# A change to a kernel

A Trainium2 kernel in raw Bass. Each change is traced through the code before it is run; then its result is given, and at the end why.

## The inputs

From the reference program:

~~~python
kernel_name = 'mk_prb_d4_jaxref_r8_b40d29'
~~~

The reference program's inputs, by name, type and shape:

~~~text
L0_attn_x: float32 [16, 256, 128]
L0_attn_Wq: float32 [128, 128]
L0_attn_bq: float32 [128]
L0_attn_Wk: float32 [128, 128]
L0_attn_bk: float32 [128]
L0_attn_Wv: float32 [128, 128]
L0_attn_bv: float32 [128]
L0_attn_Wo: float32 [128, 128]
L0_attn_bo: float32 [128]
L0_ffn_weight: float32 [128, 128]
L0_ffn_alpha: float32 [1]
L0_ffn_bias: float32 [128]
L1_attn_norm_scale: float32 [128]
L1_attn_wq: float32 [128, 16, 64]
L1_attn_wk: float32 [128, 16, 64]
L1_attn_wv: float32 [128, 16, 64]
L1_attn_w_out: float32 [16, 64, 128]
L1_attn_b_out: float32 [128]
L1_ffn_gate_w: float32 [128, 8]
L1_ffn_gate_b: float32 [8]
L1_ffn_w1: float32 [8, 128, 512]
L1_ffn_w3: float32 [8, 128, 512]
L1_ffn_w2: float32 [8, 512, 128]
L2_attn_w_qkv: float32 [384, 128]
L2_attn_w_out: float32 [128, 128]
L2_ffn_Wr: float32 [128, 8]
L2_ffn_br: float32 [8]
L2_ffn_ln_g: float32 [128]
L2_ffn_ln_b: float32 [128]
L2_ffn_W1: float32 [8, 128, 512]
L2_ffn_b1: float32 [8, 512]
L2_ffn_W2: float32 [8, 512, 128]
L2_ffn_b2: float32 [8, 128]
L3_attn_W_kv_down: float32 [128, 128]
L3_attn_W_k_up: float32 [128, 128]
L3_attn_W_v_up: float32 [128, 128]
L3_attn_W_q: float32 [128, 128]
L3_attn_W_q_rope: float32 [128, 32]
L3_attn_W_k_rope: float32 [128, 32]
L3_attn_W_o: float32 [128, 128]
L3_ffn_gate_w: float32 [128, 8]
L3_ffn_gate_b: float32 [8]
L3_ffn_w1: float32 [8, 128, 512]
L3_ffn_b1: float32 [8, 512]
L3_ffn_w2: float32 [8, 512, 128]
L3_ffn_b2: float32 [8, 128]
L3_ffn_ws1: float32 [128, 512]
L3_ffn_bs1: float32 [512]
L3_ffn_ws2: float32 [512, 128]
L3_ffn_bs2: float32 [128]
~~~

## The kernel

This version passes the check below. Parts that the changes do not touch are left out, as marked.

~~~python
from contextlib import ExitStack
import numpy as np
import concourse.bass as bass
from concourse import mybir
ALU = mybir.AluOpType
ACT = mybir.ActivationFunctionType
AX = mybir.AxisListType
F32 = mybir.dt.float32
BF16 = mybir.dt.bfloat16
HALF = mybir.dt.float16
I32 = mybir.dt.int32
P = 128
SEQ = 256
CHUNK = 512
TILES = CHUNK // P
TOKENS = 16 * SEQ
ALL = TOKENS // P
NCH = TOKENS // CHUNK
HEADS = 16
UNITS = 2 * HEADS
E = 8
FB = 4
PIECES = E * FB
# ... lines 24 to 27 left out
LINE = 384
# ... lines 29 to 31 left out
LN_EPS = 1e-5
RMS_EPS = 1e-6
# ... lines 34 to 37 left out
SLOTS = 256
TOP = {1: 2, 2: 1, 3: 2}
SLOT_TILES = {l: (k * TOKENS + E * (SLOTS - 1)) // SLOTS for l, k in TOP.items()}
# ... lines 41 to 45 left out
VECTORS = ["L0_attn_bq", "L0_attn_bk", "L0_attn_bv", "L0_attn_bo", "L0_ffn_bias", "L1_attn_norm_scale",
           "L1_attn_b_out", "L2_ffn_ln_g", "L2_ffn_ln_b", "L3_ffn_bs2"]
COL = {name: 2 * PIECES + FB + n for n, name in enumerate(VECTORS)}
ROWS = 2 * PIECES + FB + len(VECTORS)
# ... lines 50 to 54 left out
        self.sem, self.per, self.base, total = sem, per, {}, 0
        for stage, steps in STAGES.items():
# ... lines 57 to 60 left out
    def wait(self, eng, stage, i, k=0):
        assert 0 <= k < self.per[stage], (stage, k)
        eng.wait_ge(self.sem, self.value(stage, i, k))
class Chain:
    def __init__(self, eng, event, stage, i):
        self.eng, self.event, self.stage, self.i, self.k = eng, event, stage, i, 0
    def link(self, ins):
        ins.then_inc(self.event.sem, 1)
        self.event.wait(self.eng, self.stage, self.i, self.k)
        self.k += 1
    def last(self, ins):
        ins.then_inc(self.event.sem, 1)
        self.k += 1
    def settle(self):
        self.event.wait(self.eng, self.stage, self.i, self.k - 1)
    def close(self):
        assert self.k == self.event.per[self.stage], (self.stage, self.k)
# ... lines 78 to 92 left out
def build_program(nc, A, out):
    ctx = ExitStack()
    with ctx:
# ... lines 96 to 99 left out
        def sem(name):
            return ctx.enter_context(nc.semaphore(name))
# ... lines 102 to 108 left out
        head_rows = nc.dram_tensor("head_rows", [2, HEADS, 3, 8, CHUNK], HALF).ap()
        x = sb("x", [P, ALL, P])
        xd = sb("xd", [P, ALL, ROW])
        load2 = sb("load2", [P, FB * E * P])
        ident = sb("ident", [P, P])
        ident16 = sb("ident16", [P, P], BF16)
        mask16 = sb("mask16", [P, P], BF16)
        before = sb("before", [P, P])
# ... lines 117 to 125 left out
        cols = sb("cols", [P, ROWS])
        bias0 = sb("bias0", [P, 1])
        ones = sb("ones", [P, P])
        pow_half = sb("pow_half", [P, ALL])
# ... lines 130 to 135 left out
        wm = sb("wm", [P, 2, 3, PIECES * P], HALF)
        wm2 = sb("wm2", [P, 2, 2, PIECES * P], HALF)
        experts = {1: wm, 2: wm2, 3: wm}
        region = sb("region", [P, 4096])
        w1 = wm2[:, :, 0, :]
# ... lines 141 to 153 left out
        stats, mv4 = stats8[:, :, 0:6], stats8[:, :, 6:8]
        mv = sb("mv", [P, ALL, 2])
        rstd = sb("rstd", [P, 4, ALL])
# ... lines 157 to 164 left out
        xnT = sb("xnT", [P, CHUNK])
        v1 = sb("v1", [P, TILES, HEADS * HD1])
        qT = sb("qT", [P, 4, CHUNK])
        kT = sb("kT", [P, 2, CHUNK])
        tmp = sb("tmp", [P, 2, CHUNK])
        prob = sb("prob", [P, 3, CHUNK])
        probT = sb("probT", [P, 2, CHUNK])
# ... lines 172 to 179 left out
        oT = sb("oT", [P, 2, CHUNK])
        yT = tmp[:, 1, :]
        xn = tmp[:, 0, :].rearrange("p (t d) -> p t d", t=TILES)
        w0 = qT[:, 2, :].rearrange("p (n d) -> p n d", n=4)
        w0f = kT[:, 1, 0:P]
# ... lines 185 to 194 left out
        flat1 = v1[:, :, :].rearrange("p t c -> p (t c)")
# ... lines 196 to 225 left out
        for layer, free in ((2, wm), (3, wm2)):
# ... lines 227 to 249 left out
        xd_flat = xd[:, :, :].rearrange("p t c -> p (t c)")[:, 0:PIECES * P]
        acc = bank("acc")
        misc = bank("misc")
        mo = [bank("mo0"), bank("mo1")]
        pt = bank("pt")
        ob = bank("ob")
        duo = ctx.enter_context(nc.psum_tensor("duo", [P, 2, CHUNK], F32))
        trio = [mo[0], mo[1], pt]
# ... lines 258 to 264 stand in the diff
        y_out = sem("y_out")
        blank_sent = sem("blank_sent")
        rows_sent = [sem(f"rows{n}_sent") for n in range(4)]
# ... lines 268 to 270 left out
        setup_pe = sem("setup_pe")
        setup_v = sem("setup_v")
        setup_a = sem("setup_a")
# ... lines 274 to 281 stand in the diff
        stack_in = [sem(f"stack{g}_in") for g in range(4)]
        nm_in = [sem("nm0_in"), sem("nm1_in")]
        done = {name: sem(f"{name}_stages") for name in ("pe", "act", "dve", "pool")}
        passed_v = sem("passed_v")
        passed_g = sem("passed_g")
        ln_stats = event("ln_stats", N0=9, L0=9, C1=9, C2=9)
        rstd_made = sem("rstd_made")
        xn_made = event("xn_made", L0=4, R=8, A1=4)
        xn_turned = event("xn_turned", L0=1, R=1, A1=1)
        xT_made = event("xT_made", L0=1, R=1, A1=1)
        proj_full = event("proj_full", L0=4, A2=3, A3=8)
        proj_read_a = event("proj_read_a", L0=4, A2=2, A3=3)
        proj_read_v = event("proj_read_v", L0=2, A2=3, A3=13)
# ... lines 295 to 328 left out
        acc_full = event("acc_full", L0=1, A=1)
        yT_made = event("yT_made", L0=1)
        y_turned = event("y_turned", L0=1)
        x_made = event("x_made", L0=1, A=1, C=1)
# ... lines 333 to 351 left out
        def parity_tiles(layer, b):
            return sum((SLOT_TILES[l] + 1 - b) // 2 for l in TOP if l < layer)
        def results_sent(eng, layer, b, tiles):
            count = tiles * 32 + 32 * parity_tiles(layer, b)
            if not (isinstance(count, int) and count == 0):
                eng.wait_ge(y_sent[b], count)
# ... lines 358 to 366 stand in the diff
            if k < 0:
                i, k = i - 1, k + per
            elif k >= per:
# ... lines 370 to 415 left out
        def _(sp):
            def load(dst, src, s):
                sp.dma_start(dst, src).then_inc(s, 16)
            def load_up(dst, src, s):
                load(dst.rearrange("p (e f) -> p e f", e=E), src.rearrange("e d f -> d e f"), s)
            def load_down(dst, src, s):
# ... lines 422 to 428 stand in the diff
            load(rows[ROW_B1_3:ROW_B1_3 + PIECES, :], A["L3_ffn_b1"].rearrange("e (b p) -> (e b) p", p=P), const_in)
            load(rows[ROW_BS1:ROW_BS1 + FB, :], A["L3_ffn_bs1"].rearrange("(b p) -> b p", p=P), const_in)
            for name in VECTORS:
                load(rows[COL[name]:COL[name] + 1, :], A[name].rearrange("(a p) -> a p", a=1), const_in)
            for n, name in enumerate(("L1_ffn_gate_b", "L2_ffn_br", "L3_ffn_gate_b")):
                load(rb[:, n, :], A[name].rearrange("(a p) -> a p", a=1).broadcast_to([P, E]), const_in)
            for n, name in enumerate(("L1_ffn_gate_w", "L2_ffn_Wr", "L3_ffn_gate_w")):
                load(wr[:, n, :], A[name], const_in)
            for n, name in enumerate(("L2_ffn_b2", "L3_ffn_b2")):
                load(b2_32[:, n, :], A[name], const_in)
            load(tern[:, 0, :], A["L0_ffn_weight"], att_in[0])
            load(alpha, A["L0_ffn_alpha"].rearrange("(a p) -> a p", a=1).broadcast_to([P, 1]), att_in[0])
            for n, name in enumerate(("Wq", "Wk", "Wv", "Wo")):
# ... lines 442 to 450 stand in the diff
            load(region[:, W1Q:W1Q + 1024], A["L1_attn_wq"].rearrange("d h e -> d (h e)"), att_in[1])
            load(region[:, W1K:W1K + 1024], A["L1_attn_wk"].rearrange("d h e -> d (h e)"), att_in[1])
# ... lines 453 to 458 stand in the diff
                for t in range(4):
                    n = len(range(t, SLOT_TILES[l] * SLOTS // P, 4))
                    sp.dma_start(dst[:, t:SLOT_TILES[l] * SLOTS // P:4, :],
                                 blank[:, t:t + 1, :].broadcast_to([P, n, ROW])).then_inc(blank_sent, 16)
            def feed_attention(layer):
# ... lines 464 to 470 left out
                def put_rows(n, kind):
# ... lines 472 to 474 left out
                    proj_read_v.wait(sp, stage, n, low_made[kind])
                    for b, plane in enumerate(planes[kind]):
                        sp.dma_start(head_rows[kind][:, b, :, :], parts[:, plane, :]).then_inc(rows_put[kind], 16)
                def load_heads(n, g, kind):
                    if n:
                        s_full.wait(sp, stage, n - 1, 8 * g + 7)
                    if layer == 3:
                        proj_read_v.wait(sp, stage, n, rope_made[kind])
# ... lines 483 to 486 left out
                    own = head_rows[kind][4 * g:4 * g + 4]
                    if layer == 3:
                        sp.dma_start((head_q[3], head_k3)[kind][g][HEAD0:HEAD0 + OWN_ROWS, :, :],
                                     own.rearrange("j b e c -> (b e) j c")).then_inc(stack_in[g], 16)
# ... lines 491 to 493 left out
                    else:
                        for j in range(4):
                            sp.dma_start(head_q[2][g][OWN_ROWS * j:OWN_ROWS * (j + 1), j, :],
                                         own[j].rearrange("b e c -> (b e) c")).then_inc(stack_in[g], 16)
                def send_rows(i, e):
                    g, b = e // 2, e % 2
                    nm_turned.wait(sp, stage, i, e)
                    own = slice(SEQ * b, SEQ * (b + 1))
# ... lines 502 to 517 left out
                for i in range(NCH):
                    more = i < NCH - 1
# ... lines 520 to 542 left out
            def feed_combine(layer):
# ... lines 544 to 546 left out
                def step(c, half, b, first):
                    if not first:
                        x_made.wait(sp, f"C{layer}", c - 2)
# ... lines 550 to 573 left out
            for c in range(NCH):
                x_made.wait(sp, "C3", c)
                sp.dma_start(y_dst[c], x[:, TILES * c:TILES * (c + 1), :]).then_inc(y_out, 16)
            sp.wait_ge(y_out, 16 * NCH)
        @block.gpsimd
# ... lines 579 to 605 stand in the diff
                    in_=xd[:, t, :], in_offset=None).then_inc(rows_sent[layer], 16)
            def attention(layer):
                stage = f"A{layer}"
                stage_closed(pool, f"T{layer}")
# ... lines 610 to 635 left out
            def send_results(layer):
                def step(s, half, b, first):
# ... lines 638 to 640 left out
                    for t in range(2):
                        pool.indirect_dma_start(
                            out=results[layer],
                            out_offset=bass.IndirectOffsetOnAxis(ap=dest_no[:, 2 * b + t:2 * b + t + 1], axis=0),
# ... lines 645 to 653 stand in the diff
                pool.sem_inc(done["pool"], 1)
                if layer == 2:
                    pool.wait_ge(att_in[3], 16 * N_ATT[3])
                    for n, w in ((0, w3qr), (2, w3kr)):
                        for r in range(4):
                            pool.tensor_copy(rope_w[:, n, r, :], w)
                            pool.tensor_copy(rope_w[:, n + 1, r, 0:16], w[:, 16:32])
                            last = pool.tensor_copy(rope_w[:, n + 1, r, 16:32], w[:, 0:16])
                    last.then_inc(w3_prep, 1)
# ... lines 663 to 666 left out
        def _(act):
            def copy(dst, src):
                return act.activation(dst, src, ACT.Copy)
            act.wait_ge(att_in[0], 16 * N_ATT[0])
            act.activation(tern[:, 1, :], tern[:, 0, :], ACT.Abs, accum_out=tsum[:, 0:1]).then_inc(setup_a, 1)
            act.wait_ge(setup_pe, 1)
            copy(cols[:, :], misc[:, 0:ROWS]).then_inc(setup_a, 1)
            act.wait_ge(setup_pe, 2)
            copy(tsum[:, 1:2], misc[:, 0:1]).then_inc(setup_a, 1)
            act.wait_ge(setup_pe, 3)
            copy(w2t[:, :, :], mo[0][:, :].rearrange("p (n i) -> p n i", n=4)).then_inc(setup_a, 1)
            act.wait_ge(setup_pe, 4)
            copy(w0f, misc[:, 0:P]).then_inc(setup_a, 1)
            act.wait_ge(setup_a, 5)
            def split(layer):
# ... lines 682 to 711 stand in the diff
                    sh_down.wait(act, "S3", c - 1, n)
                act.activation(shared_h[:, n, :], shared_up_bank[n][:, :], ACT.Gelu,
                               bias=cols[:, ROW_BS1 + n:ROW_BS1 + n + 1]).then_inc(sh_act.sem, 1)
            def router(layer):
                stage = f"R{layer}"
                def turned_chunk(i, first):
                    xn_turned.wait(act, stage, i)
                    if layer == 1 and not first:
                        lg_full.wait(act, stage, i - 1)
                    copy(turned_rows_of(layer, i), pt[:, :]).then_inc(xT_made.sem, 1)
# ... lines 722 to 734 left out
                if layer == 2:
                    route.wait(act, "T2", 0, 5)
                    act.activation(lg[:, 4, :, :], lg[:, 3, :, :], ACT.Exp).then_inc(route_exp.sem, 1)
                else:
                    route.wait(act, f"T{layer}", 0, 11)
                    act.activation(sc[:, 3, :], sc[:, 2, :], ACT.Exp).then_inc(route_exp.sem, 1)
                act.sem_inc(done["act"], 1)
            def experts_act(layer):
                stage = f"M{layer}"
                last = SLOT_TILES[layer] - 1
                def turned_rows(s, b):
                    xg_turned.wait(act, stage, s)
                    src = pt[:, SLOTS * b:SLOTS * (b + 1)]
                    if layer == 2:
                        ins = act.activation(x32[:, b, :], src, ACT.Identity,
                                             scale=cols[:, COL["L2_ffn_ln_g"]:COL["L2_ffn_ln_g"] + 1],
                                             bias=cols[:, COL["L2_ffn_ln_b"]:COL["L2_ffn_ln_b"] + 1])
# ... lines 752 to 763 left out
                def step(s, half, b, first):
# ... lines 765 to 768 left out
                    for h in range(2):
# ... lines 770 to 774 left out
                        else:
                            if not first:
                                hl_made.wait(act, stage, s - 2, h)
                            for f in range(2):
                                at = (ROW_B1_2 if layer == 2 else ROW_B1_3) + 2 * h + f
                                ins = act.activation(hids[b][:, h, SLOTS * f:SLOTS * (f + 1)],
                                                     sco[h][:, SLOTS * f:SLOTS * (f + 1)],
                                                     ACT.Relu if layer == 2 else ACT.Gelu,
                                                     bias=cols[:, bass.ds(e * FB + at, 1)])
# ... lines 784 to 815 left out
            def attention(layer):
# ... lines 817 to 820 left out
                def high(i, n, at, src, scale):
# ... lines 822 to 848 left out
                def exps(i, p, h):
# ... lines 850 to 852 left out
                    src = trio[(2 * p + h) % 3][:, 0:LINE]
                    own = slice(LINE * h, LINE * (h + 1))
# ... lines 855 to 888 left out
            def x_high(i, parity):
                xn_turned.wait(act, "A1", i)
                act.activation(x16[parity][:, 0, :], ob[:, :], ACT.Identity,
                               scale=cols[:, COL["L1_attn_norm_scale"]:COL["L1_attn_norm_scale"] + 1])\
# ... lines 893 to 960 left out
        def _(pe):
            def mm(dst, lhsT, rhs, start, stop):
                return pe.matmul(dst, lhsT, rhs, start=start, stop=stop)
# ... lines 964 to 968 left out
            pe.transpose(misc[:, 0:ROWS], rows[:, :], ident[0:ROWS, 0:ROWS]).then_inc(setup_pe, 1)
            pe.wait_ge(setup_a, 2)
            pe.wait_ge(setup_v, 1)
            mm(misc[:, 0:1], ones[:, :], tsum[:, 0:1], True, True).then_inc(setup_pe, 1)
            pe.wait_ge(att_in[0], 16 * N_ATT[0])
# ... lines 974 to 977 left out
            pe.transpose(misc[:, 0:P], tern[:, 2, :], ident[:, :]).then_inc(setup_pe, 1)
            pe.wait_ge(setup_a, 5)
            def tile_of(layer, i, t):
# ... lines 981 to 993 stand in the diff
            def shared_up(c, n):
                if c:
                    sh_act.wait(pe, "S3", c - 1, n)
                mm(shared_up_bank[n][:, :], ws1[:, n * P:(n + 1) * P], turned_rows_of(3, c), True, True)\
# ... lines 998 to 1010 left out
            def router(layer):
                stage = f"R{layer}"
                stage_closed(pe, ORDER[ORDER.index(stage) - 1])
                if layer == 3:
                    pe.wait_ge(att_in[3], 16 * N_ATT[3])
# ... lines 1016 to 1021 left out
                def turn_chunk(i, first):
                    xn_made.wait(pe, stage, i, 7)
                    if not first:
                        xT_made.wait(pe, stage, i - 1)
                    for t in range(TILES):
                        ins = pe.transpose(pt[:, t * P:(t + 1) * P], xn[:, t, :], ident[:, :])
                    ins.then_inc(xn_turned.sem, 1)
                def logits(i):
                    xT_made.wait(pe, stage, i)
# ... lines 1031 to 1059 left out
            def experts_pe(layer):
                stage = f"M{layer}"
                w = experts[layer]
                last = SLOT_TILES[layer] - 1
# ... lines 1064 to 1089 left out
                def down(s, b, h, e, start):
# ... lines 1091 to 1094 left out
                    for t in range(2):
                        y = dst[:, P * t:P * (t + 1)]
                        if h == 0 and layer > 1:
                            for hl in range(2):
                                mm(y, pick16[:, bass.ds(e * P, P)], b2[:, layer - 2, hl, :], t == 0 and hl == 0, False)
                        for f in range(2):
                            at = (2 * h + f) * P
                            ins = mm3(y, lambda hl: hb[:, h, hl, SLOTS * f + P * t:SLOTS * f + P * (t + 1)],
                                      lambda hl: w[:, hl, DOWN[layer], bass.ds(e * (FB * P) + at, P)],
# ... lines 1104 to 1110 stand in the diff
                    start = isinstance(s, int) and s == 0
                    e_next = None
                    for h in range(2):
# ... lines 1114 to 1134 left out
            def attention(layer):
                stage = f"A{layer}"
                if layer == 3:
                    pe.wait_ge(w3_prep, 1)
                    pe.wait_ge(att_in[3], 16 * N_ATT[3])
                pe.wait_ge(v_ones2, 2 * (layer - 1))
                after = kept[layer]
                def project(dst, w, src):
                    mm(dst[:, :], w, src, True, True).then_inc(proj_full.sem, 1)
                def rope(dst, n, src):
                    project(dst, rope_w[:, n, :, :].rearrange("p r c -> p (r c)"), src)
                def values(i, dst, w, src):
                    for t in range(TILES):
                        ins = mm(dst[:, t * P:(t + 1) * P], src(t), w, t == 0, t == TILES - 1)
                    ins.then_inc(proj_full.sem, 1)
# ... lines 1150 to 1256 left out
                def out_proj(i):
                    oT_made.wait(pe, stage, i)
                    if layer == 2 and i < NCH - 2:
                        proj_read_v.wait(pe, stage, i + 2, 2)
# ... lines 1261 to 1263 left out
                    ins.then_inc(acc_full.sem, 1)
# ... lines 1265 to 1291 left out
                for p in range(-LEAD[layer], 0):
                    at = rows_ahead(layer, p, True)
                    if at:
                        turn_maxima(*at)
# ... lines 1296 to 1315 stand in the diff
            def turn_x1(i):
                xn_made.wait(pe, "A1", i, 3)
                for t in range(TILES):
                    ins = pe.transpose(ob[:, t * P:(t + 1) * P], xn[:, t, :], ident[:, :])
                ins.then_inc(xn_turned.sem, 1)
            def q_proj(i, j, parity):
# ... lines 1322 to 1324 left out
                mm3(misc[:, :], w1_block(W1Q, j), lambda hl: x16[parity][:, hl, :], True, True).then_inc(q_full.sem, 1)
            def k_proj(i, j, parity):
                step1(oT_made, pe, i, j - 3)
                mm3(ob[:, :], w1_block(W1K, j), lambda hl: x16[parity][:, hl, :], True, True).then_inc(k_full.sem, 1)
# ... lines 1329 to 1459 left out
            for c in range(EARLY, NCH):
                for n in range(FB):
                    shared_down(c, n)
                    if c < NCH - 1:
# ... lines 1464 to 1470 stand in the diff
            dve.tensor_scalar(tsum[:, 3:4], tsum[:, 1:2], -0.7 / (P * P), None, ALU.mult).then_inc(setup_v, 1)
            dve.wait_ge(setup_v, 3)
            dve.tensor_scalar(tern[:, 1, :], tern[:, 0, :], tsum[:, 3:4], alpha, ALU.is_lt, ALU.mult)\
                .then_inc(setup_v, 1)
            dve.tensor_scalar(tern[:, 2, :], tern[:, 0, :], tsum[:, 2:3], alpha, ALU.is_gt, ALU.mult)\
                .then_inc(setup_v, 1)
            dve.wait_ge(setup_v, 5)
            dve.tensor_tensor(tern[:, 2, :], tern[:, 2, :], tern[:, 1, :], ALU.subtract).then_inc(setup_v, 1)
            dve.tensor_tensor(bias0[:, :], cols[:, COL["L0_attn_bo"]:COL["L0_attn_bo"] + 1],
                              cols[:, COL["L0_ffn_bias"]:COL["L0_ffn_bias"] + 1], ALU.add).then_inc(setup_v, 1)
            dve.tensor_copy(ident16[:, :], ident[:, :]).then_inc(setup_v, 1)
# ... lines 1482 to 1485 left out
            dve.tensor_tensor(b2[:, :, 1, :], b2_32, b2[:, :, 0, :], ALU.subtract).then_inc(setup_v, 1)
            dve.wait_ge(setup_v, 12)
            def split(layer):
                for n, (src, kind) in enumerate(split_from(layer)):
                    made = SPLITS[layer] - len(split_from(layer)) + n + 1
                    dve.wait_ge(hi_made, made)
# ... lines 1492 to 1509 stand in the diff
                    dve.tensor_scalar(dst(tile, t), x[:, bass.ds(tile, 1), :].rearrange("p a d -> p (a d)"),
                                      mv[:, bass.ds(tile, 1), 0:1].rearrange("p a d -> p (a d)"),
                                      rstd[:, slot, bass.ds(tile, 1)],
# ... lines 1513 to 1525 stand in the diff
                return a.rearrange("p (o e) -> p o e", o=1).broadcast_to([P, n, m])
            def best(ch, src, onehot, top, first, rank):
                ch.link(dve.tensor_reduce(top, src, AX.X, ALU.max))
                ch.link(dve.tensor_tensor(first, src, along(top), ALU.is_equal))
                ch.link(dve.tensor_tensor(first, first, across(rank_w[:, :]), ALU.mult))
                ch.link(dve.tensor_reduce(rank, first, AX.X, ALU.max))
                ch.link(dve.tensor_tensor(onehot, first, along(rank), ALU.is_equal))
            def add_shared(c):
                sh_down.wait(dve, "S3", c, FB - 1)
                dst = x[:, TILES * c:TILES * (c + 1), :]
                dve.tensor_tensor(dst, dst, shared_out[c % 2][:, :].rearrange("p (t d) -> p t d", t=TILES), ALU.add)\
                    .then_inc(sh_added.sem, 1)
# ... lines 1538 to 1544 stand in the diff
                        xn_turned.wait(dve, stage, i - 1)
                        dve.sem_inc(passed_v, 1)
                    normalise(stage, i, to_xn, 1, 4)
                both_norms(0, True)
                with dve.Fori(0, NCH - 1) as i:
                    both_norms(i + 1, False)
                lg_full.wait(dve, stage, NCH - 1)
                dve.tensor_tensor(lg[:, 0, :, :], misc[:, 0:ALL * E].rearrange("p (t e) -> p t e", t=ALL),
                                  across(rb[:, layer - 1, :]), ALU.add).then_inc(lg_made.sem, 1)
                lg_made.wait(dve, f"T{layer}", 0)
                xn_made.wait(dve, stage, NCH - 1, 7)
# ... lines 1556 to 1623 left out
            def experts_dve(layer):
                stage = f"M{layer}"
                last = SLOT_TILES[layer] - 1
                def rows_low(s, b, first):
                    xh_made.wait(dve, stage, s)
                    src = pt[:, SLOTS * b:SLOTS * (b + 1)]
                    if layer == 2:
                        if not first:
                            up_full.wait(dve, stage, s - 2, 1)
                        src = x32[:, b, :]
# ... lines 1634 to 1693 left out
            def combine(layer):
# ... lines 1695 to 1697 left out
                def step(c, half, b, first):
                    dve.wait_ge(yc_in[b], half * (16 * TOP[layer]) + (16 * TOP[layer] + before_layer))
                    for j in range(TOP[layer]):
                        for t in range(TILES):
                            tile = c * TILES + t
                            xt = x[:, bass.ds(tile, 1), :].rearrange("p a d -> p (a d)")
                            last = dve.scalar_tensor_tensor(out=xt, in0=qT[:, 2 * b + j, t * P:(t + 1) * P],
# ... lines 1705 to 1726 left out
            def attention(layer):
                stage = f"A{layer}"
                scale = SCALE2 if layer == 2 else SCALE3
# ... lines 1730 to 1754 left out
                def low(i, n, src, by):
# ... lines 1756 to 1809 left out
                def turn_rows(i, e):
# ... lines 1811 to 1814 left out
                    src = misc[0:4, 0:SEQ].rearrange("p (q c) -> p q c", q=2) if layer == 2 else duo[0:4, :, LINE:CHUNK]
# ... lines 1816 to 1834 left out
                def add(event, made, i, k):
# ... lines 1836 to 1861 left out
                for p in range(-LEAD[layer], 0):
                    at = rows_ahead(layer, p, True)
                    if at:
# ... lines 1865 to 1888 stand in the diff
            dve.tensor_copy(ident_h[:, :], ident[:, :]).then_inc(v_ones, 1)
            router(1)
            def x_low(i, parity):
                xT_made.wait(dve, "A1", i)
                col = COL["L1_attn_norm_scale"]
# ... lines 1894 to 1905 left out
            def v_low(i, j):
                v_high.wait(dve, "A1", i, j)
                dve.tensor_tensor(v16[:, j % 2, :, 1, :, 0:HD1], misc[:, :].rearrange("p (t h c) -> p t h c", t=TILES, h=2),
                                  v16[:, j % 2, :, 0, :, 0:HD1], ALU.subtract).then_inc(v_made.sem, 1)
            def maxima(i, p):
# ... lines 1911 to 1915 left out
                dve.scalar_tensor_tensor(
# ... lines 1917 to 1919 left out
                    .broadcast_to([P, 4, P]), op0=ALU.mult, op1=ALU.mult).then_inc(diag_made.sem, 1)
# ... lines 1921 to 1995 left out
def constants():
# ... lines 1997 to 2002 left out
    own = (head[:, None] == np.arange(4)[None, :]).astype(f32)
# ... lines 2004 to 2036 left out
~~~

## The check

Each version is built for the chip and then run in the instruction-level simulator with its race detector on. The run must end, and the outputs must be finite and agree with the reference within bounds. A version can fail by a data race, a semaphore race, a deadlock, NaN or inf, wrong values, a read of memory that it has not written, or a refusal by the build. The simulator fills memory that was never written with NaN and refuses most reads of bytes that still belong to an earlier tile. The race detector takes semaphore waits and drains, with what follows from them, as order. Queue order serves between TensorE's matmuls and transposes, except in the row-tile case below; on another engine it does not order a compute instruction's write after an earlier compute instruction's read, whatever the distance. It also counts as data races, when nothing orders them, two engines on one PSUM bank and 32-partition quadrant, reads included; two matmuls from different row tiles of one tiling mode into one bank and quadrant; and two Pool instructions in which different Q7 cores both read or both write the same 16 partitions, the cores being counted from each operand's start partition. A wait on an engine's compute instruction covers its earlier compute instructions. Most reads of SBUF or PSUM bytes last written under another tensor's name are refused, padding included.

## Change 1, to the kernel above

~~~diff
--- before.py
+++ after.py
@@ -258,7 +258,7 @@
         sco = [duo[:, 0, :], duo[:, 1, :]]
         shared_up_bank = [mo[0], mo[1], ob, sco[0]]
         shared_out = [sco[1], acc]
-        x_in = sem("x_in")
+        x_in = [sem(f"x{n}_in") for n in range(4)]
         const_in = sem("const_in")
         att_in = [sem(f"att{n}_in") for n in range(4)]
         exp_in = [sem(f"exp{n}_in") for n in range(4)]
@@ -274,8 +274,8 @@
         setup_g = sem("setup_g")
         hi_made = sem("hi_made")
         lo_made = sem("lo_made")
-        w1_high = sem("w1_high")
-        w1_low = sem("w1_low")
+        split1_high = sem("split1_high")
+        split1_low = sem("split1_low")
         w3_prep = sem("w3_prep")
         rows_put = [sem("q_rows_put"), sem("k_rows_put")]
         stack_set = sem("stack_set")
@@ -358,9 +358,17 @@
         CHOSEN = {1: 12, 2: 4, 3: 12}
         N_ATT = [8, 5, 0, 10]
         def split_from(layer):
-            return {1: [(load2[:, :], 0), (xd_flat, 1), (flat1, 2)], 2: [(xd_flat, 0), (load2[:, :], 1)],
+            return {2: [(xd_flat, 0), (load2[:, :], 1)],
                     3: [(xd_flat, 0), (load2[:, :], 2)]}[layer]
-        SPLITS = {1: 3, 2: 5, 3: 7}
+        SPLITS = {2: 2, 3: 4}
+        QUARTER = PIECES * P // 4
+        def quarters(dst, src):
+            return [(dst[:, QUARTER * n:QUARTER * (n + 1)], src[:, QUARTER * n:QUARTER * (n + 1)]) for n in range(4)]
+        split1 = [[part for dst, src in ((wm[:, hl, 1, :], xd_flat), (wm[:, hl, 2, :], flat1), (w1[:, hl, :], region[:, :]),
+                                         (wm[:, hl, 0, :], load2[:, :])) for part in quarters(dst, src)]
+                  for hl in range(2)]
+        BESIDE_L0 = {c: range(2 * c - 4, 2 * c - 2) for c in range(2, NCH)}
+        AFTER_L0 = range(12, 16)
         DOWN = {1: 2, 2: 1, 3: 2}
         def at_step(event, eng, stage, i, k):
             per = event.per[stage]
@@ -422,7 +430,8 @@
                 load(dst.rearrange("p (n d) -> p n d", d=P),
                      src.rearrange("e f d -> (e f) d").rearrange("(n p) d -> p n d", p=P), s)
             x_src = A["L0_attn_x"].rearrange("b s d -> (b s) d").rearrange("(c t p) d -> c p t d", p=P, t=TILES)
-            load(x[:, 0:TILES, :], x_src[0], x_in)
+            for c in range(NCH):
+                load(x[:, TILES * c:TILES * (c + 1), :], x_src[c], x_in[c // 2])
             for dst, name in CONSTS:
                 load(dst, A[name], const_in)
             load(rows[ROW_B1_2:ROW_B1_2 + PIECES, :], A["L2_ffn_b1"].rearrange("e (b p) -> (e b) p", p=P), const_in)
@@ -442,9 +451,6 @@
                 load(w0[:, n, :], A["L0_attn_" + name], att_in[0])
             load(w2raw[:, 0:3, :], A["L2_attn_w_qkv"].rearrange("(n p) i -> p n i", p=P), att_in[0])
             load(w2raw[:, 3, :], A["L2_attn_w_out"], att_in[0])
-            for c in range(1, NCH):
-                load(x[:, TILES * c:TILES * (c + 1), :], x_src[c], x_in)
-            load_up(load2[:, :], A["L1_ffn_w1"], exp_in[1])
             load_up(xd_flat, A["L1_ffn_w3"], exp_in[1])
             sp.wait_ge(setup_pe, 3)
             load_down(flat1, A["L1_ffn_w2"], exp_in[1])
@@ -453,6 +459,7 @@
             load(region[:, W1V:W1V + 1024], A["L1_attn_wv"].rearrange("d h e -> d (h e)"), att_in[1])
             load(region[:, W1O:W1O + 1024].rearrange("p (j d) -> p j d", j=8), A["L1_attn_w_out"].rearrange("h e d -> (h e) d").rearrange("(j p) d -> p j d", p=P), att_in[1])
             load(b1_row[0:1, :], A["L1_attn_b_out"].rearrange("(a p) -> a p", a=1), att_in[1])
+            load_up(load2[:, :], A["L1_ffn_w1"], exp_in[1])
             sp.wait_ge(const_in, 16 * N_CONST)
             for l in TOP:
                 dst = slot_rows[l].rearrange("(t p) c -> p t c", p=P)
@@ -579,27 +586,37 @@
         def _(pool):
             pool.memset(pow_half[:, :], -0.5).then_inc(setup_g, 1)
             pool.wait_ge(setup_g, 1)
-            def norms(layer):
-                count = 1 + 2 * layer + (5 if layer > 1 else 0) + (5 if layer > 2 else 0)
+            NORM_OPS = (2, 7, 7, 2)
+            def norm_chunk(layer, c):
+                count = 1 + NCH * sum(NORM_OPS[:layer]) + NORM_OPS[layer] * c
                 def link(ins):
                     nonlocal count
                     ins.then_inc(setup_g, 1)
                     pool.wait_ge(setup_g, count + 1)
                     count += 1
+                own = slice(TILES * c, TILES * (c + 1))
+                var = mv[:, own, 1]
                 before_stage = {0: "N0", 1: "L0", 2: "C1", 3: "C2"}[layer]
-                ln_stats.wait(pool, before_stage, NCH - 1, 8)
-                link(pool.tensor_scalar(rstd[:, 0, :], mv[:, :, 1], LN_EPS, None, ALU.add))
-                last = pool.tensor_tensor(rstd[:, 1, :], rstd[:, 0, :], pow_half[:, :], ALU.pow)
+                ln_stats.wait(pool, before_stage, c, 8)
+                link(pool.tensor_scalar(rstd[:, 0, own], var, LN_EPS, None, ALU.add))
+                last = pool.tensor_tensor(rstd[:, 1, own], rstd[:, 0, own], pow_half[:, own], ALU.pow)
                 if layer in (1, 2):
                     link(last)
-                    link(pool.tensor_tensor(rstd[:, 2, :], rstd[:, 1, :], rstd[:, 1, :], ALU.mult))
-                    link(pool.tensor_tensor(rstd[:, 0, :], rstd[:, 2, :], mv[:, :, 1], ALU.mult))
-                    link(pool.tensor_scalar(rstd[:, 2, :], rstd[:, 0, :], RMS_EPS if layer == 1 else LN_EPS,
+                    link(pool.tensor_tensor(rstd[:, 2, own], rstd[:, 1, own], rstd[:, 1, own], ALU.mult))
+                    link(pool.tensor_tensor(rstd[:, 0, own], rstd[:, 2, own], var, ALU.mult))
+                    link(pool.tensor_scalar(rstd[:, 2, own], rstd[:, 0, own], RMS_EPS if layer == 1 else LN_EPS,
                                             None, ALU.add))
-                    link(pool.tensor_tensor(rstd[:, 0, :], rstd[:, 2, :], pow_half[:, :], ALU.pow))
-                    last = pool.tensor_tensor(rstd[:, 3, :], rstd[:, 1, :], rstd[:, 0, :], ALU.mult)
+                    link(pool.tensor_tensor(rstd[:, 0, own], rstd[:, 2, own], pow_half[:, own], ALU.pow))
+                    last = pool.tensor_tensor(rstd[:, 3, own], rstd[:, 1, own], rstd[:, 0, own], ALU.mult)
                 link(last)
                 pool.sem_inc(rstd_made, 1)
+            def norms(layer):
+                for c in range(NCH):
+                    norm_chunk(layer, c)
+            def split1_piece(n):
+                pool.wait_ge(split1_high, n + 1)
+                (low, src), (high, _) = split1[1][n], split1[0][n]
+                pool.tensor_tensor(low, src, high, ALU.subtract).then_inc(split1_low, 1)
             def send_row_tile(layer, j, t):
                 pool.indirect_dma_start(
                     out=slot_rows[layer], out_offset=bass.IndirectOffsetOnAxis(ap=slot_no[:, j, t:t + 1], axis=0),
@@ -645,9 +662,17 @@
                             in_=y_sb[:, b, t, :], in_offset=None).then_inc(y_sent[b], 16)
                 slot_tiles(pool, layer, step)
             norms(0)
+            for c in range(NCH):
+                for n in BESIDE_L0.get(c, ()):
+                    split1_piece(n)
+                norm_chunk(1, c)
+            pool.wait_ge(split1_low, 12)
             pool.sem_inc(done["pool"], 1)
+            for n in AFTER_L0:
+                split1_piece(n)
             for layer in (1, 2, 3):
-                norms(layer)
+                if layer > 1:
+                    norms(layer)
                 pool.sem_inc(done["pool"], 1)
                 pool.sem_inc(done["pool"], 1)
                 attention(layer)
@@ -682,30 +707,47 @@
                 act.wait_ge(exp_in[layer], 16 * len(split_from(layer)))
                 for src, n in split_from(layer):
                     copy(experts[layer][:, 0, n, :], src).then_inc(hi_made, 1)
-            def turned(stage, i):
-                xn_turned.wait(act, stage, i, 0)
-                copy(xnT[:, :], misc[:, :]).then_inc(xT_made.sem, 1)
-            def finish(stage, i):
-                acc_full.wait(act, stage, i, 0)
+            def split1_piece(n):
+                if n < 12:
+                    if n == 0:
+                        act.wait_ge(exp_in[1], 16 * 2)
+                    if n == 8:
+                        act.wait_ge(att_in[1], 16 * N_ATT[1])
+                elif n == 12:
+                    act.wait_ge(exp_in[1], 16 * 3)
+                copy(*split1[0][n]).then_inc(split1_high, 1)
+            def turned0(c):
+                xn_turned.wait(act, "L0", c)
+                copy(xnT[:, :], mo[0][:, :]).then_inc(xT_made.sem, 1)
+            def squares0(c):
+                bias = [cols[:, COL[name]:COL[name] + 1] for name in ("L0_attn_bq", "L0_attn_bk", "L0_attn_bv")]
+                proj_full.wait(act, "L0", c, 0)
+                if c:
+                    proj_read_v.wait(act, "L0", c - 1, 0)
+                act.activation(mo[1][:, :], sco[0][:, :], ACT.Square, bias=bias[0]).then_inc(proj_read_a.sem, 1)
+                proj_full.wait(act, "L0", c, 1)
+                act.activation(probT[:, 0, :], sco[1][:, :], ACT.Square, bias=bias[1]).then_inc(proj_read_a.sem, 1)
+                proj_full.wait(act, "L0", c, 2)
+                if c:
+                    proj_read_v.wait(act, "L0", c - 1, 1)
+                act.activation(kT[:, 0, :], pt[:, :], ACT.Identity, bias=bias[2]).then_inc(proj_read_a.sem, 1)
+            turned0(0)
+            squares0(0)
+            for c in range(NCH):
+                more = c < NCH - 1
+                proj_read_v.wait(act, "L0", c, 0)
+                act.activation(qT[:, 1, :], qT[:, 0, :], ACT.Exp, scale=-0.5).then_inc(proj_read_a.sem, 1)
+                if more:
+                    turned0(c + 1)
+                acc_full.wait(act, "L0", c)
                 act.activation(yT, acc[:, :], ACT.Identity, bias=bias0[:, 0:1]).then_inc(yT_made.sem, 1)
-            with act.Fori(0, NCH) as i:
-                turned("L0", i)
-                ch = Chain(act, proj_read_a, "L0", i)
-                for n, name in enumerate(("L0_attn_bq", "L0_attn_bk")):
-                    proj_full.wait(act, "L0", i, n)
-                    ch.last(act.activation((oT[:, 0, :], yT)[n], sco[n][:, :], ACT.Square,
-                                           bias=cols[:, COL[name]:COL[name] + 1]))
-                proj_full.wait(act, "L0", i, 2)
-                ch.last(act.activation(kT[:, 0, :], pt[:, :], ACT.Identity,
-                                       bias=cols[:, COL["L0_attn_bv"]:COL["L0_attn_bv"] + 1]))
-                proj_read_v.wait(act, "L0", i, 0)
-                ch.last(act.activation(qT[:, 1, :], qT[:, 0, :], ACT.Exp, scale=-0.5))
-                ch.close()
-                finish("L0", i)
+                if more:
+                    squares0(c + 1)
+                for n in BESIDE_L0.get(c, ()):
+                    split1_piece(n)
             act.sem_inc(done["act"], 1)
-            split(1)
-            act.wait_ge(att_in[1], 16 * N_ATT[1])
-            copy(w1[:, 0, :], region[:, :]).then_inc(w1_high, 1)
+            for n in AFTER_L0:
+                split1_piece(n)
             def shared(c, n):
                 sh_up.wait(act, "S3", c, n)
                 if c:
@@ -981,13 +1023,27 @@
                 if layer == 1:
                     return xnT[:, t * P:(t + 1) * P]
                 return kept[layer]["xT"][:, i, t * P:(t + 1) * P]
-            def turn_x(stage, i, dst=misc):
-                xn_made.wait(pe, stage, i, 3)
+            def turn_x0(c):
+                xn_made.wait(pe, "L0", c, 3)
+                if c:
+                    xT_made.wait(pe, "L0", c - 1)
                 for t in range(TILES):
-                    ins = pe.transpose(dst[:, t * P:(t + 1) * P], xn[:, t, :], ident[:, :])
+                    ins = pe.transpose(mo[0][:, t * P:(t + 1) * P], xn[:, t, :], ident[:, :])
                 ins.then_inc(xn_turned.sem, 1)
-            def finish(stage, i):
-                yT_made.wait(pe, stage, i, 0)
+            def project0(c, n):
+                if n == 0:
+                    xT_made.wait(pe, "L0", c)
+                if c:
+                    proj_read_a.wait(pe, "L0", c - 1, n)
+                mm((sco[0], sco[1], pt)[n][:, :], w0[:, n, :], xnT[:, :], True, True).then_inc(proj_full.sem, 1)
+            def direct0(c):
+                if c:
+                    yT_made.wait(pe, "L0", c - 1)
+                mm(acc[:, :], w0f, xnT[:, :], True, False)
+            def finish0(c):
+                yT_made.wait(pe, "L0", c)
+                if c:
+                    x_made.wait(pe, "L0", c - 1)
                 for t in range(TILES):
                     ins = pe.transpose(misc[:, t * P:(t + 1) * P], yT[:, t * P:(t + 1) * P], ident[:, :])
                 ins.then_inc(y_turned.sem, 1)
@@ -1104,7 +1160,10 @@
                                       t == 0 and h == 0 and f == 0 and layer == 1, t == 1 and h == 1 and f == 1)
                     ins.then_inc(down_done.sem, 1)
                 stage_closed(pe, f"A{layer}")
-                pe.wait_ge(lo_made, SPLITS[layer])
+                if layer == 1:
+                    pe.wait_ge(split1_low, 16)
+                else:
+                    pe.wait_ge(lo_made, SPLITS[layer])
                 turn_rows(0, 0, 0, True)
                 def step(s, half, b, e_before, e, load_next):
                     end = isinstance(s, int) and s == last
@@ -1296,20 +1355,28 @@
                     maxima(*ahead(layer, p, True))
                 for i in range(NCH):
                     chunk(i, i % 2, i < NCH - 1)
-            with pe.Fori(0, NCH) as i:
-                turn_x("L0", i)
-                xT_made.wait(pe, "L0", i, 0)
-                for n, dst in enumerate((sco[0], sco[1], pt)):
-                    mm(dst[:, :], w0[:, n, :], xnT[:, :], True, True).then_inc(proj_full.sem, 1)
-                mm(acc[:, :], w0f, xnT[:, :], True, False)
-                proj_read_a.wait(pe, "L0", i, 3)
+            turn_x0(0)
+            for n in range(3):
+                project0(0, n)
+            direct0(0)
+            for c in range(NCH):
+                more = c < NCH - 1
+                proj_read_a.wait(pe, "L0", c, 3)
                 mm(ob[:, :], head_sum, qT[:, 1, :], True, True).then_inc(proj_full.sem, 1)
-                proj_read_v.wait(pe, "L0", i, 1)
-                mm(acc[:, :], w0[:, 3, :], oT[:, 0, :], False, True).then_inc(acc_full.sem, 1)
-                finish("L0", i)
+                if more:
+                    turn_x0(c + 1)
+                proj_read_v.wait(pe, "L0", c, 1)
+                mm(acc[:, :], w0[:, 3, :], qT[:, 3, :], False, True).then_inc(acc_full.sem, 1)
+                if more:
+                    project0(c + 1, 0)
+                    project0(c + 1, 1)
+                finish0(c)
+                if more:
+                    project0(c + 1, 2)
+                    direct0(c + 1)
             pe.sem_inc(done["pe"], 1)
             router(1)
-            pe.wait_ge(w1_low, 1)
+            pe.wait_ge(split1_low, 12)
             def w1_block(offset, j):
                 return lambda hl: w1[:, hl, offset + j * P:offset + (j + 1) * P]
             pe.wait_ge(v_ones, 4)
@@ -1464,7 +1531,22 @@
                         shared_up(c + 1, n)
         @block.vector
         def _(dve):
+            def measure(stage, i):
+                dve.sem_inc(passed_v, 1)
+                for t in range(TILES):
+                    dve.bn_stats(stats[:, t, :], x[:, bass.ds(i * TILES + t, 1), :].rearrange("p a d -> p (a d)"))\
+                        .then_inc(ln_stats.sem, 1)
+                ln_stats.wait(dve, stage, i, 3)
+                dve.sem_inc(passed_v, 1)
+                for t in range(TILES):
+                    dve.bn_aggr(mv4[:, t, :], stats[:, t, :]).then_inc(ln_stats.sem, 1)
+                ln_stats.wait(dve, stage, i, 7)
+                dve.sem_inc(passed_v, 1)
+                dve.tensor_copy(mv[:, bass.ds(i * TILES, TILES), :], mv4).then_inc(ln_stats.sem, 1)
             dve.memset(ones[:, :], 1.0).then_inc(setup_v, 1)
+            for c in range(NCH):
+                dve.wait_ge(x_in[c // 2], 32)
+                measure("N0", c)
             dve.wait_ge(const_in, 16 * N_CONST)
             dve.wait_ge(setup_a, 3)
             dve.tensor_scalar(tsum[:, 2:3], tsum[:, 1:2], 0.7 / (P * P), None, ALU.mult).then_inc(setup_v, 1)
@@ -1492,18 +1574,6 @@
                     dve.tensor_tensor(experts[layer][:, 1, kind, :], src, experts[layer][:, 0, kind, :], ALU.subtract)\
                         .then_inc(lo_made, 1)
                 dve.wait_ge(lo_made, SPLITS[layer])
-            def measure(stage, i):
-                dve.sem_inc(passed_v, 1)
-                for t in range(TILES):
-                    dve.bn_stats(stats[:, t, :], x[:, bass.ds(i * TILES + t, 1), :].rearrange("p a d -> p (a d)"))\
-                        .then_inc(ln_stats.sem, 1)
-                ln_stats.wait(dve, stage, i, 3)
-                dve.sem_inc(passed_v, 1)
-                for t in range(TILES):
-                    dve.bn_aggr(mv4[:, t, :], stats[:, t, :]).then_inc(ln_stats.sem, 1)
-                ln_stats.wait(dve, stage, i, 7)
-                dve.sem_inc(passed_v, 1)
-                dve.tensor_copy(mv[:, bass.ds(i * TILES, TILES), :], mv4).then_inc(ln_stats.sem, 1)
             def normalise(stage, i, dst, slot, k):
                 for t in range(TILES):
                     tile = i * TILES + t
@@ -1513,13 +1583,13 @@
                                       ALU.subtract, ALU.mult).then_inc(xn_made.sem, 1)
             def to_xn(tile, t):
                 return xn[:, t, :]
+            def normalise0(c):
+                dve.wait_ge(rstd_made, c + 1)
+                if c:
+                    xn_turned.wait(dve, "L0", c - 1)
+                normalise("L0", c, to_xn, 1, 0)
             def to_rows(tile, t):
                 return xd[:, bass.ds(tile, 1), 0:P].rearrange("p a d -> p (a d)")
-            def finish(stage, i):
-                y_turned.wait(dve, stage, i, 0)
-                dst = x[:, bass.ds(i * TILES, TILES), :]
-                dve.tensor_tensor(dst, dst, misc[:, :].rearrange("p (t d) -> p t d", t=TILES), ALU.add)\
-                    .then_inc(x_made.sem, 1)
             def along(a, n=ALL, m=E):
                 return a.rearrange("p (t o) -> p t o", o=1).broadcast_to([P, n, m])
             def across(a, n=ALL, m=E):
@@ -1538,7 +1608,7 @@
             def router(layer):
                 stage = f"R{layer}"
                 stage_closed(dve, ORDER[ORDER.index(stage) - 1])
-                dve.wait_ge(rstd_made, layer + 1)
+                dve.wait_ge(rstd_made, NCH * (layer + 1))
                 def both_norms(i, first):
                     normalise(stage, i, to_rows, 3 if layer == 2 else 1, 0)
                     if not first:
@@ -1865,24 +1935,24 @@
                         turn_rows(*at)
                     maxima(*ahead(layer, p, True))
                 chunks1(dve, chunk)
-            dve.wait_ge(x_in, 16 * NCH)
-            with dve.Fori(0, NCH) as i:
-                measure("N0", i)
-            dve.wait_ge(rstd_made, 1)
-            with dve.Fori(0, NCH) as i:
-                normalise("L0", i, to_xn, 1, 0)
-                proj_read_a.wait(dve, "L0", i, 1)
-                dve.tensor_tensor(qT[:, 0, :], oT[:, 0, :], yT, ALU.add).then_inc(proj_read_v.sem, 1)
-                proj_full.wait(dve, "L0", i, 3)
-                dve.tensor_tensor(oT[:, 0, :], kT[:, 0, :], ob[:, :], ALU.mult).then_inc(proj_read_v.sem, 1)
-                finish("L0", i)
-                x_made.wait(dve, "L0", i)
-                measure("L0", i)
+            normalise0(0)
+            for c in range(NCH):
+                proj_read_a.wait(dve, "L0", c, 1)
+                dve.tensor_tensor(qT[:, 0, :], mo[1][:, :], probT[:, 0, :], ALU.add).then_inc(proj_read_v.sem, 1)
+                if c < NCH - 1:
+                    normalise0(c + 1)
+                proj_full.wait(dve, "L0", c, 3)
+                dve.tensor_tensor(qT[:, 3, :], kT[:, 0, :], ob[:, :], ALU.mult).then_inc(proj_read_v.sem, 1)
+                if c:
+                    x_made.wait(dve, "L0", c - 1)
+                    measure("L0", c - 1)
+                y_turned.wait(dve, "L0", c)
+                dst = x[:, TILES * c:TILES * (c + 1), :]
+                dve.tensor_tensor(dst, dst, misc[:, :].rearrange("p (t d) -> p t d", t=TILES), ALU.add)\
+                    .then_inc(x_made.sem, 1)
+            x_made.wait(dve, "L0", NCH - 1)
+            measure("L0", NCH - 1)
             dve.sem_inc(done["dve"], 1)
-            split(1)
-            dve.wait_ge(w1_high, 1)
-            dve.tensor_tensor(w1[:, 1, :], region[:, :], w1[:, 0, :], ALU.subtract).then_inc(w1_low, 1)
-            dve.wait_ge(w1_low, 1)
             dve.memset(v16[:, :, :, 0, :, HD1:HD1 + 1], 1.0).then_inc(v_ones, 1)
             dve.memset(v16[:, :, :, 1, :, HD1:HD1 + 1], 0.0).then_inc(v_ones, 1)
             dve.memset(sixteen16[:, :], 16.0).then_inc(v_ones, 1)
~~~

### Trace

1. Hunks in order.
 - `x_in` becomes four semaphores; `w1_high`/`w1_low` become `split1_high`/`split1_low`.
 - `split_from` loses layer 1, and `SPLITS` becomes {2: 2, 3: 4}. `split1` gives 16 quarter pieces: xd_flat 0-3, flat1 4-7, region 8-11, load2 12-15.
 - SP loads all of x first. The `load2` load moves behind the `region` and `b1_row` loads.
 - Pool norms work per chunk on `rstd`/`mv`/`setup_g`, and Pool computes the low halves.
 - ACT, PE and DVE have L0 unrolled and pipelined over mo[0], mo[1], duo, pt, ob, acc, misc, qT[:,3], probT[:,0] and kT[:,0].
 - Expert PE waits on `split1_low` 16, and attention 1 on 12.
 - DVE measures N0 early, and the router waits on `NCH * (layer + 1)`.

2. x loads. Chunks 0 and 1 increment `x_in[0]`, and chunks 6 and 7 increment `x_in[3]`. DVE waits `wait_ge(x_in[c // 2], 32)`, which is the full total of two DMAs of 16. No partial total is awaited, so this wait has a single meaning.

3. Weight loads. On `exp_in[1]` SP issues `load_up(xd_flat, ...)`, then after `sp.wait_ge(setup_pe, 3)` it issues `load_down(flat1, ...)`. Four `region` loads and `b1_row` follow on `att_in[1]`, then `load_up(load2[:, :], A["L1_ffn_w1"], exp_in[1])`. Each helper issues one DMA of 16, so the total is 48. Between the flat1 load and the load2 load the printed lines hold no wait.

4. The consumer is ACT `split1_piece(0)`: `act.wait_ge(exp_in[1], 16 * 2)`. Piece 0 reads xd_flat and piece 4 reads flat1. Can 32 be reached other than by those two DMAs? All three may be in flight. A mixture such as 12 + 10 + 10 gives 32 with flat1 incomplete. The Trainium skill's DMA page says completion is not FIFO per issuing engine, and that two DMAs in flight on one semaphore let a threshold pass before the earlier one has landed.

5. Does something else hold load2 back until ACT has passed this wait? ACT reaches it in L0 trip c = 2. SP's only gate near there is `setup_pe` 3, raised in setup, before L0. Later pieces wait `att_in[1]` at n == 8 and `exp_in[1]` 48 only at n == 12, which is after flat1 has been read at n = 4..7. The old code waited for 16 * 3, the whole total. Nothing printed closes this; the wait at 32 can be met by different increments.

6. L0 pipeline, PE banks.
 - mo[0]: `turn_x0(c)` waits `xT_made` c-1, the ACT read. For c = 0, `pe.wait_ge(setup_a, 5)` covers the w2t copy.
 - duo and pt: `project0(c, n)` waits `proj_read_a` (c-1, n).
 - acc: `direct0` waits `yT_made` c-1.
 - misc: `finish0` waits `x_made` c-1.
 - ob: its write in trip c follows PE's wait `proj_read_v` (c-1, 1).
 These banks are ordered.

7. ACT side.
 - mo[1] is written after `proj_read_v` (c-1, 0) and read by DVE after `proj_read_a` (c, 1).
 - probT[:,0] is under the same wait.
 - kT[:,0] waits `proj_read_v` (c-1, 1).
 - xnT for c+1 waits `xn_turned` c+1, a PE instruction later than `direct0(c)`.
 - yT for c waits `acc_full` c, which follows `finish0(c-1)`.
 - qT[:,1] for c+1 follows `acc_full` c, past the head-sum read.
 No overlap remains here.

8. DVE side.
 - qT[:,0] for c+1 waits `proj_read_a` (c+1, 1), after Exp c.
 - qT[:,3] is a separate slice from w0 in qT[:,2]. Its rewrite waits `proj_full` (c+1, 3), issued after the acc matmul that read it.
 - xn is rewritten after `xn_turned` c-1.

9. Event counts. PE issues `proj_full` as 0,1,2 for c = 0, then 3, then 0,1,2 of the next chunk; at c = 7 only 3. This gives four per chunk, in order. ACT gives `proj_read_a` 0,1,2,3 and DVE gives `proj_read_v` 0,1. Both are consistent with L0=4 and L0=2.

10. Deadlock, trip c = 0. PE waits for Exp 0; ACT needs `proj_read_v` 0, which DVE gives. DVE normalises chunk 1 after `xn_turned` 0. PE issues head_sum, turns chunk 1, and waits for the DVE product, which needs only head_sum. ACT turns chunk 1, then waits `acc_full` 0. Trip 3 has the same shape, and trip 7 drops the lookahead. Every wait has an earlier producer.

11. Pool. Layer 0 uses 2 links per chunk and layer 1 uses 7, so `norm_chunk(1, 0)` starts at 1 + 8*2 = 17, matching `NORM_OPS`. `rstd` own slices for layer 1 are rewritten after `ln_stats` L0 c, and DVE issued that after normalising chunk c. `BESIDE_L0` runs pieces 0,1 at c = 2 up to 10,11 at c = 7, then 12-15. `split1_low` reaches 12, then 16. The router's 8 * 2 = 16 matches `rstd_made`.

12. xd is rewritten by the router after the stages close. Pool's `done` comes after `split1_low` 12, so pieces 0-11 are finished. Whether hidden SP lines still use old `lo_made` counts cannot be seen, and nothing is rested on them.

13. Weighing: the L0 pipeline closes on its own waits. The `exp_in[1]` wait at 32 out of 48, with three unordered DMAs in flight, is structural and not dependent on a schedule. A data race on flat1 is its consequence. The forecast is a semaphore race report at ACT's `wait_ge(exp_in[1], 16 * 2)`.

Verdict before the run: it fails with a semaphore race (chance of passing: 8 in 100).

### Result

The version failed with a semaphore race.

~~~text
SemaphoreRace: Activation (I-4040) waits for semaphore $110 exp1_in >= 32, which can be met by SP (I-103) (incremented it to 16), SP (I-105) (incremented it to 32) and also by SP (I-105) (incremented it to 32), SP (I-111) (incremented it to 48): on hardware the wait may pass after either.
~~~

## Trying a fix

Steps 4 and 5 found this fault. SP I-103 is the xd_flat load, I-105 flat1 and I-111 load2, all on exp1_in. The wait of I-4040 for 32 needs load2's increments ordered after the first two loads; one SP wait supplies that and keeps the total of 48.

~~~diff
--- before.py
+++ after.py
@@ -460,4 +460,5 @@
             load(region[:, W1O:W1O + 1024].rearrange("p (j d) -> p j d", j=8), A["L1_attn_w_out"].rearrange("h e d -> (h e) d").rearrange("(j p) d -> p j d", p=P), att_in[1])
             load(b1_row[0:1, :], A["L1_attn_b_out"].rearrange("(a p) -> a p", a=1), att_in[1])
+            sp.wait_ge(exp_in[1], 16 * 2)
             load_up(load2[:, :], A["L1_ffn_w1"], exp_in[1])
             sp.wait_ge(const_in, 16 * N_CONST)
~~~

The load of `load2` is issued only after 32 has been reached by the xd_flat and flat1 loads, so its increments follow those that ACT counts. The new SP wait depends on DMAs already issued, so it adds no cycle, and no count or buffer changes. The remaining risk is a fault that the first message hid, likely in left-out lines that reuse `load2`, xd or the `lo_made` counts. Chance of passing: 77 in 100.

The patched version failed with a data race.

~~~text
RaceCondition: Single-core race (core 0)
WRITE(region) without proper synchronization with prior op READ(region) which is Pool instruction #73, but this WRITE is only synchronized with Pool instructions through #22.
Prior Instruction I-1840 :  PL TensorTensor wait:S[split1_high]>=9 out=[dt.float16@wm2_set+8192:[[16384, 128], [1, 1024]]] in=[dt.float32@region_set:[[4096, 128], [1, 1024]], dt.float16@wm2_set:[[16384, 128], [1, 1024]]] op=AluOpType.subtract  update:S[split1_low]++1
Current Instruction I-29882 : DVE Memset out=[dt.float16@region_set+1088:[[8192, 128], [264, 8], [66, 2]]] mode=Const constant=15360  update:S[v_ones]++1
~~~

### A second try, on top of the first

The first fault is gone: the semaphore race is no longer reported, and a data race that it hid now shows. Pool I-1840 waits `split1_high` >= 9, so it is `split1_piece(8)`; it reads the first 1024 floats, 4096 bytes, of `region`. DVE I-29882, a memset of 1.0 to the ones column of `v16`, starts at half-word 1088 of `region`, byte 2176, inside that quarter. The change removed `dve.wait_ge(w1_high, 1)`, the DVE subtraction and `dve.wait_ge(w1_low, 1)`, and gave these reads to Pool; the stage wait stands only in `router(1)`, after the memsets. DVE needs Pool's pieces 8 and 9 finished, so `split1_low` 12 before the first memset serves both. Pool's wait on `split1_high` carries ACT's reads along. PE already waits 12.

~~~diff
--- before.py
+++ after.py
@@ -1955,4 +1955,5 @@
             measure("L0", NCH - 1)
             dve.sem_inc(done["dve"], 1)
+            dve.wait_ge(split1_low, 12)
             dve.memset(v16[:, :, :, 0, :, HD1:HD1 + 1], 1.0).then_inc(v_ones, 1)
             dve.memset(v16[:, :, :, 1, :, HD1:HD1 + 1], 0.0).then_inc(v_ones, 1)
~~~

All readers of `region` among the split pieces precede the twelfth increment of `split1_low`, which only Pool makes, so both `v16` memsets follow them. Pool needs only ACT's high pieces and the L0 statistics, which DVE has issued before this wait, so no cycle arises. No count changes. A left-out use of `load2` or `wm` that relied on the old full split could still race, since pieces 12 to 15 may be running. Chance of passing: 77 in 100.

The patched version passed the check.

The run confirms that the two waits together pass; the patched version was not run on a chip. They cure both faults. The SP wait gives up load2 in flight beside xd_flat and flat1 and holds back later SP work. "The wait of I-4040 for 32 needs" is too strict: a semaphore of its own for load2 would do. "Pool needs only" omits the N0 statistics, also issued earlier. "likely in left-out lines" was a guess; the second fault was in printed lines.

## Why change 1 failed

A count identifies the loads that have landed only if no increment outside them can help to reach it. The first message applies this rule, and the Trainium skill's DMA page supports it: completion is not FIFO per issuing engine, and only a DMA's full count means that its data landed. Before the change `act.wait_ge(exp_in[layer], 16 * len(split_from(layer)))` asked for 48, the whole total. A chip could be harmed too (not run): ACT could split xd_flat or flat1 bytes that have not landed, and the same page reports stale reads from such sharing on trn2.

The second fault has its own rule: when reads move to another engine, a later write to the same storage must be ordered, by waits or drains or what follows from them, after that engine's last such read. The second message shows that `v16` lies in `region`. Before the change DVE did the subtraction itself and then passed `dve.wait_ge(w1_low, 1)` ahead of its memsets.

The trace in hindsight. The forecast was right. Steps 3 to 5 decided it, and they hold. Step 12 met left-out SP lines and rested nothing on them. The result settles the doubt of step 5, whether some hold on load2 existed: the checker found none. The data race on flat1 that step 13 calls a consequence shares this cause, and the patched version does not have it, since both counted loads must finish before load2 is issued.

The trace did not look at the `v16` memsets. In the changed code they follow `dve.sem_inc(done["dve"], 1)` without the earlier `split(1)` and `w1_low` waits. The first try's run showed this as a second fault. Step 11 followed `split1_low` to 12 and 16, and step 1 named its waits on PE; the question left out was which DVE write had relied on the removed waits.

To carry over. When a change lowers a DMA wait from a semaphore's full total to a partial one, so as to start on the early loads, check every DMA on that semaphore that the count leaves out: its increments must be ordered after the wait, or after those of the counted loads, as the SP wait orders them here. If they are ordered after neither, the partial count does not say which loads have landed. When it also moves work to another engine, look for later writes that the removed waits had protected.
